# A change to a kernel

A Trainium2 kernel in Tile for eight cores. Each change is traced through the code before it is run; then its result is given, and at the end why.

## The inputs

From the reference program:

~~~python
kernel_name = 'mk_decoder_preln_d1_seqx_r8_ae37d6'
~~~

The reference program's inputs, by name, type and shape, before any split over the cores:

~~~text
x: bfloat16 [32, 64, 512]
ctx_4096: bfloat16 [32, 64, 512]
L0_attn_qkv_w: bfloat16 [12288, 512]
L0_attn_out_w: bfloat16 [512, 4096]
L0_attn_gate_w: bfloat16 [4096, 512]
L0_attn_norm_w: bfloat16 [4096]
L0_xattn_Wq: bfloat16 [64, 64]
L0_xattn_bq: bfloat16 [64]
L0_xattn_Wk: bfloat16 [64, 64]
L0_xattn_bk: bfloat16 [64]
L0_xattn_Wv: bfloat16 [64, 64]
L0_xattn_bv: bfloat16 [64]
L0_ffn_identity: bfloat16 [512, 512]
~~~

## The kernel

This version passes the check below.

~~~python
from contextlib import ExitStack
import ml_dtypes
import numpy as np
import concourse.bass as bass
import concourse.tile as tile
from concourse import mybir
BF = mybir.dt.bfloat16
F32 = mybir.dt.float32
ALU = mybir.AluOpType
ACT = mybir.ActivationFunctionType
AX = mybir.AxisListType
GROUPS = [list(range(8))]
ALL = ("core_a", "core_b", "hbm")
NJ = 4
NH = 4
def input_shard_spec():
    return {
        "L0_attn_qkv_w": (ALL, None),
        "L0_attn_gate_w": (ALL, None),
        "L0_attn_out_w": (None, ALL),
        "L0_attn_norm_w": (ALL,),
    }
def _constants():
    heads, layer, n_layers = 32, 1, 32
    base = 1.0 / 2.0 ** (8.0 / heads)
    factor = 1.0 - layer / (n_layers - 1 + 1e-5) + 1e-5
    slope = base ** (np.arange(heads) + 1.0) * factor
    p = np.arange(128)
    same = (p[:, None] // 64) == (p[None, :] // 64)
    diff = p[None, :] - p[:, None]
    keep = same & (diff >= 0)
    mask = np.where(keep[None], np.exp(-slope[:, None, None] * np.maximum(diff, 0)[None]), 0.0)
    mask = mask.reshape(8, NH, 128, 128).transpose(0, 2, 1, 3).reshape(8, 128, NH * 128)
    ident = np.eye(128)
    sel = np.zeros((128, 4, 64))
    for t in range(4):
        for c in range(16):
            sel[c::16, t, 4 * c + t] = 1.0
    twice = np.concatenate([np.eye(128)[:, :64], np.eye(128)[:, :64]], axis=1)
    common = np.concatenate([ident, sel.reshape(128, 256), twice], axis=1)
    return mask.astype(ml_dtypes.bfloat16), common.astype(ml_dtypes.bfloat16)
def kernel(tc, ins, outs):
    nc = tc.nc
    mask_np, common_np = _constants()
    mask_d = nc.inline_tensor(mask_np, name="decay_mask")
    common_d = nc.inline_tensor(common_np, name="ident_sel")
    x, ctx = ins["x"], ins["ctx_4096"]
    qkvw, gw, ow = ins["L0_attn_qkv_w"], ins["L0_attn_gate_w"], ins["L0_attn_out_w"]
    with ExitStack() as es:
        P = es.enter_context(tc.sbuf_pool(name="const", bufs=1))
        W = es.enter_context(tc.sbuf_pool(name="work", bufs=3))
        S = es.enter_context(tc.sbuf_pool(name="small", bufs=4))
        PS = es.enter_context(tc.psum_pool(name="psum", bufs=2))
        es.enter_context(nc.allow_non_contiguous_dma(reason="small parameter vectors"))
        ET = mybir.EngineType
        es.enter_context(tc.manual_schedule(engines={ET.PE, ET.Activation, ET.DVE, ET.SP}))
        common = P.tile([128, 512], BF, name="common")
        ident = common[:, 0:128]
        sel = common[:, 128:384].rearrange("p (t c) -> p t c", t=4)
        twice = common[0:64, 384:512]
        ctxs = P.tile([64, 4, 512], BF, name="ctxs")
        wqk = P.tile([64, 192], BF, name="wqk")
        bqk = P.tile([64, 3], BF, name="bqk")
        uf = P.tile([64, 1], F32, name="uf")
        bvf = P.tile([128, 1], F32, name="bvf")
        bvrow = P.tile([1, 64], BF, name="bvrow")
        xs = [P.tile([128, 4, 512], BF, name=f"xs{j}") for j in range(NJ)]
        xT = [P.tile([128, 4, 4, 128], BF, name=f"xT{j}") for j in range(NJ)]
        wqkT = P.tile([128, 4, 4, 256], BF, name="wqkT")
        wvT = P.tile([128, 4, 512], BF, name="wvT")
        gT = P.tile([128, 4, 512], BF, name="gT")
        oT = P.tile([128, 4, 512], BF, name="oT")
        iT = P.tile([128, 4, 512], BF, name="iT")
        nw = P.tile([128, 4], BF, name="nw")
        nwf = P.tile([128, 4], F32, name="nwf")
        mask = P.tile([128, 4, 128], BF, name="mask")
        xres = P.tile([128, 3, 512], BF, name="xres")
        ones = P.tile([128, 128], BF, name="ones")
        avg = P.tile([128, 128], BF, name="avg")
        mhalf = P.tile([128, 4], F32, name="mhalf")
        amat = P.tile([64, 64], BF, name="amat")
        wvp = P.tile([64, 64], BF, name="wvp")
        wvD = P.tile([128, 128], BF, name="wvD")
        PT = [P.tile([128, 4, 4, 128], BF, name=f"PT{j}") for j in range(NJ)]
        recv01 = P.tile([128, 514], BF, name="recv01")
        recv2 = P.tile([64, 514], BF, name="recv2")
        recv3 = P.tile([128, 4, 514], BF, name="recv3")
        gath01 = P.tile([128, 8, 512], BF, name="gath01")
        gath2 = P.tile([64, 8, 512], BF, name="gath2")
        gath3 = [P.tile([64, 8, 256], BF, name=f"gath3{h}") for h in range(2)]
        res01 = P.tile([128, 512], BF, name="res01")
        res2 = P.tile([64, 512], BF, name="res2")
        res3 = [P.tile([64, 256], BF, name=f"res3{h}") for h in range(2)]
        part = {}
        warm = P.tile([128, 512], BF, name="warm")
        xv = x.rearrange("(j t h) c f -> j (h c) t f", j=4, t=4, h=2)
        nc.scalar.dma_start(out=xs[0][:, 0:2], in_=xv[0][:, 0:2])
        nc.scalar.dma_start(out=xs[0][:, 2:4], in_=xv[0][:, 2:4])
        nc.scalar.dma_start(out=common[:], in_=common_d[:, :])
        nc.vector.memset(warm[:], 0.0)
        nc.vector.memset(ones[:], 1.0)
        nc.vector.memset(mhalf[:], -0.5)
        nc.vector.memset(avg[:], 1.0 / 512.0)
        nc.vector.memset(wvD[:], 0.0)
        nc.scalar.activation(out=nwf[:, 0:1], in_=mhalf[:, 0:1], func=ACT.Silu)
        for i in range(NH):
            nc.sync.dma_start_transpose(out=wvT[:, :, i * 128:(i + 1) * 128],
                                        in_=qkvw[i * 384 + 256:i * 384 + 384, :])
        for i in range(NH):
            nc.sync.dma_start_transpose(out=wqkT[:, :, i, :], in_=qkvw[i * 384:i * 384 + 256, :])
        nc.gpsimd.dma_start(out=mask[:], in_=mask_d[bass.ds(nc.gpsimd.partition_id(), 1), :, :].rearrange("o p (i n) -> (o p) i n", i=4))
        for k, n in enumerate(("L0_xattn_Wq", "L0_xattn_Wk", "L0_xattn_Wv")):
            nc.gpsimd.dma_start(out=wqk[:, k * 64:(k + 1) * 64], in_=ins[n][:, :])
        pid = nc.sync.partition_id()
        nc.sync.dma_start(out=ctxs[:], in_=ctx.rearrange("(j r) c f -> r c j f", j=4)[bass.ds(pid, 1)].rearrange("o c j f -> (o c) j f"))
        nc.sync.dma_start_transpose(out=gT[:], in_=gw[:, :])
        for k, n in enumerate(("L0_xattn_bq", "L0_xattn_bk", "L0_xattn_bv")):
            nc.sync.dma_start(out=bqk[:, k:k + 1], in_=ins[n].rearrange("(p o) -> p o", o=1))
        nc.sync.dma_start(out=xs[1][:], in_=xv[1])
        nc.sync.dma_start(out=nw[:], in_=ins["L0_attn_norm_w"].rearrange("(i p) -> p i", p=128))
        nc.sync.dma_start_transpose(out=oT[:], in_=ow[:, :])
        nc.sync.dma_start(out=xs[2][:], in_=xv[2])
        nc.sync.dma_start(out=xs[3][:], in_=xv[3])
        nc.sync.dma_start_transpose(out=iT[:], in_=ins["L0_ffn_identity"][:, :])
        xrv = x.rearrange("(j r) c f -> r c j f", j=4)[bass.ds(pid, 1)].rearrange("o c j f -> (o c) j f")
        nc.sync.dma_start(out=xres[64:128, 0, :], in_=xrv[:, 1])
        nc.sync.dma_start(out=xres[0:64, 0, :], in_=xrv[:, 0])
        nc.sync.dma_start(out=xres[0:64, 1:3, :], in_=xrv[:, 2:4])
        def warm_up(n, tag="mm", bufs=4):
            ps = PS.tile([128, 512], F32, name="pw", tag=tag, bufs=bufs)
            for k in range(n):
                nc.tensor.matmul(ps[:], lhsT=warm[:, 0:128], rhs=warm[:], start=k == 0, stop=k == n - 1)
        def rstd_of(var_ap, n, p, eps, scale, tag):
            t = S.tile([p, n], F32, name=f"ve_{tag}", tag=f"ve_{tag}")
            nc.vector.tensor_scalar(out=t[:], in0=var_ap, scalar1=scale, scalar2=eps, op0=ALU.mult, op1=ALU.add)
            r = S.tile([p, n], F32, name=f"rs_{tag}", tag=f"rs_{tag}")
            nc.gpsimd.tensor_tensor(out=r[:], in0=t[:], in1=mhalf[0:p, 0:n], op=ALU.pow)
            return r
        lnr = {}
        def ln_stats(j, t0, n):
            mv = S.tile([128, n, 2], F32, name="mv", tag=f"mv{n}")
            st = S.tile([128, n, 6], F32, name="st", tag=f"st{n}")
            for t in range(n):
                nc.vector.bn_stats(out=st[:, t, :], in_=xs[j][:, t0 + t, :])
            for t in range(n):
                nc.vector.bn_aggr(out=mv[:, t, :], in_=st[:, t, :])
            r = rstd_of(mv[:, :, 1], n, 128, 1e-5, 1.0, f"x{n}")
            for t in range(n):
                lnr[j, t0 + t] = (mv[:, t, 0:1], r[:, t:t + 1])
        def ln_apply(j, t, dst):
            m, r = lnr[j, t]
            nc.vector.tensor_scalar(out=dst, in0=xs[j][:, t, :], scalar1=m, scalar2=r, op0=ALU.subtract, op1=ALU.mult)
        def ln_head(t):
            xn = W.tile([128, 512], BF, name="xn", bufs=2)
            ln_apply(0, t, xn[:])
            ps = PS.tile([128, 4, 128], BF, name="pxT", tag="sa", bufs=2)
            for k in range(4):
                nc.tensor.transpose(ps[:, k, :], xn[:, k * 128:(k + 1) * 128], ident)
            nc.scalar.copy(out=xT[0][:, t], in_=ps[:])
        xn4 = {}
        def ln_rows(j, t):
            if t == 0:
                xn4[j] = W.tile([128, 4, 512], BF, name="prob", tag="prob", bufs=2)
            ln_apply(j, t, xn4[j][:, t, :])
            if t == 3:
                nc.sync.dma_start_transpose(out=xT[j][:].rearrange("p t k n -> p (t k) n"),
                                            in_=xn4[j][:].rearrange("p t f -> p (t f)"))
        def xattn_setup():
            tp = PS.tile([64, 132], F32, name="tp", tag="p2", bufs=2)
            nc.tensor.matmul(tp[:, 0:64], lhsT=wqk[:, 0:64], rhs=wqk[:, 64:128], start=True, stop=True)
            nc.tensor.matmul(tp[:, 64:128], lhsT=wqk[:, 128:192], rhs=twice[:, 0:64], start=True, stop=True)
            nc.tensor.matmul(tp[:, 128:129], lhsT=wqk[:, 64:128], rhs=bqk[:, 0:1], start=True, stop=True)
            nc.vector.tensor_copy(out=amat[:], in_=tp[:, 0:64])
            nc.vector.tensor_copy(out=wvp[:], in_=tp[:, 64:128])
            nc.vector.tensor_copy(out=uf[:], in_=tp[:, 128:129])
        def xattn_setup2():
            tp = PS.tile([128, 132], F32, name="tp2", tag="p2", bufs=2)
            nc.tensor.matmul(tp[:, 0:64], lhsT=twice, rhs=wvp[:], start=True, stop=True)
            nc.tensor.matmul(tp[:, 64:65], lhsT=twice, rhs=bqk[:, 2:3], start=True, stop=True)
            nc.tensor.matmul(tp[0:1, 66:130], lhsT=bqk[:, 2:3], rhs=twice[:, 0:64], start=True, stop=True)
            for h in range(2):
                nc.vector.tensor_copy(out=wvD[h * 64:(h + 1) * 64, h * 64:(h + 1) * 64], in_=tp[h * 64:(h + 1) * 64, 0:64])
            nc.vector.tensor_copy(out=bvf[:], in_=tp[:, 64:65])
            nc.vector.tensor_copy(out=bvrow[:], in_=tp[0:1, 66:130])
        qk, prob = {}, {}
        def xattn_qk(j):
            q = W.tile([64, 512], BF, name="xq", bufs=2)
            ps = PS.tile([64, 512], F32, name="pqk", tag="p2", bufs=2)
            nc.tensor.matmul(ps[:], lhsT=amat[:], rhs=ctxs[:, j, :], start=True, stop=True)
            nc.vector.tensor_scalar(out=q[:], in0=ps[:], scalar1=uf[:], scalar2=None, op0=ALU.add)
            qk[j] = q
        def xattn_r(j, t):
            q = qk[j]
            if t == 0:
                prob[j] = (W.tile([128, 4, 512], BF, name="prob", tag="prob", bufs=2),
                           S.tile([128, 4], F32, name="psums"), S.tile([128, 4], F32, name="nmax"))
            pr, sm, nm = prob[j]
            ps = PS.tile([128, 512], F32, name="pR", tag="p2", bufs=2)
            nc.tensor.matmul(ps[:], lhsT=q[:, t * 128:(t + 1) * 128], rhs=ctxs[:, j, :], start=True, stop=True)
            nc.vector.tensor_reduce(out=nm[:, t:t + 1], in_=ps[:], axis=AX.X, op=ALU.max, negate=True)
            nc.scalar.activation(out=pr[:, t, :], in_=ps[:], func=ACT.Exp, bias=nm[:, t:t + 1], accum_out=sm[:, t:t + 1])
        def xattn_scale(j):
            pr, sm, nm = prob[j]
            rc = S.tile([128, 4], F32, name="prec")
            nc.vector.reciprocal(out=rc[:], in_=sm[:])
            for t in range(4):
                nc.vector.tensor_scalar(out=pr[:, t, :], in0=pr[:, t, :], scalar1=rc[:, t:t + 1], scalar2=None, op0=ALU.mult)
            nc.sync.dma_start_transpose(out=PT[j][:].rearrange("p t k n -> p (t k) n"),
                                        in_=pr[:].rearrange("p t f -> p (t f)"))
        qT, kT, gS, vS, GT, SQ, ST = {}, {}, {}, {}, {}, {}, {}
        def proj(j, lhs, func, scale, tag):
            ps = PS.tile([128, 512], F32, name="pj", tag="mm", bufs=4)
            for kk in range(4):
                nc.tensor.matmul(ps[:], lhsT=lhs[:, kk, :], rhs=xT[j][:, :, kk, :], start=kk == 0, stop=kk == 3)
            o = W.tile([128, 512], BF, name=f"o{tag}", tag=f"o{tag}", bufs=4 if tag == "g" else 3)
            nc.scalar.activation(out=o[:], in_=ps[:], func=func, scale=scale)
            return o
        def unit_qk(j, i):
            qT[j, i] = proj(j, wqkT[:, :, i, 0:128], ACT.Silu, 1.0, "q")
            kT[j, i] = proj(j, wqkT[:, :, i, 128:256], ACT.Silu, 1.0, "k")
        def unit_g(j, i):
            gS[j, i] = proj(j, gT[:, :, i * 128:(i + 1) * 128], ACT.Tanh, 0.5, "g")
        def unit_v(j, t):
            ps = PS.tile([128, 512], F32, name="pv", tag="mm", bufs=4)
            for kk in range(4):
                nc.tensor.matmul(ps[:], lhsT=xT[j][:, t, kk, :], rhs=wvT[:, kk, :], start=kk == 0, stop=kk == 3)
            o = W.tile([128, 512], BF, name="ov", bufs=7)
            nc.scalar.activation(out=o[:], in_=ps[:], func=ACT.Silu)
            vS[j, t] = o
        def unit_s(j, i):
            ps = PS.tile([128, 4, 128], F32, name="pS", tag="sa")
            for t in range(4):
                sl = slice(t * 128, (t + 1) * 128)
                nc.tensor.matmul(ps[:, t, :], lhsT=kT[j, i][:, sl], rhs=qT[j, i][:, sl], start=True, stop=True)
            o = W.tile([128, 4, 128], BF, name="oS", bufs=4)
            nc.vector.tensor_tensor(out=o[:], in0=ps[:], in1=mask[:, i:i + 1, :].to_broadcast([128, 4, 128]), op=ALU.mult)
            ST[j, i] = o
        def unit_t(j, i):
            ps = PS.tile([128, 512], F32, name="pA", tag="sa")
            for t in range(4):
                nc.tensor.matmul(ps[:, t * 128:(t + 1) * 128], lhsT=vS[j, t][:, i * 128:(i + 1) * 128],
                                 rhs=ST[j, i][:, t, :], start=True, stop=True)
            g = W.tile([128, 512], BF, name="GT", bufs=6)
            sq = W.tile([128, 512], BF, name="SQ", bufs=4)
            nc.vector.scalar_tensor_tensor(out=g[:], in0=gS[j, i][:], scalar=1.0, in1=ps[:], op0=ALU.add, op1=ALU.mult)
            nc.scalar.activation(out=sq[:], in_=ps[:], func=ACT.Square)
            GT[j, i], SQ[j, i] = g, sq
        psO = {}
        def unit_o(j, t, heads=range(NH)):
            if 0 in heads:
                psO[j, t] = PS.tile([128, 512], F32, name="pO", tag="mm", bufs=4)
            ps = psO[j, t]
            for i in heads:
                nc.tensor.matmul(ps[:], lhsT=GT[j, i][:].rearrange("p (n t) -> p t n", t=4)[:, t, :], rhs=oT[:, i, :],
                                 start=i == 0, stop=i == NH - 1)
            if NH - 1 in heads:
                if j < NJ - 1 or t % 2:
                    nc.scalar.copy(out=part[j][:, t, 0:512], in_=ps[:])
                else:
                    nc.vector.tensor_copy(out=part[j][:, t, 0:512], in_=ps[:])
        def unit_ohead(j, i):
            for t in range(4):
                unit_o(j, t, (i,))
        def unit_ss(j):
            nc.vector.memset(part[j][:, :, 513:514], 0.0)
            ps = PS.tile([128, 4, 2], F32, name="pSS", tag="sa")
            for t in range(4):
                for i in range(NH):
                    nc.tensor.matmul(ps[:, t, 0:1], lhsT=SQ[j, i][:].rearrange("p (n t) -> p t n", t=4)[:, t, :], rhs=ones[:, 0:1],
                                     start=i == 0, stop=i == NH - 1)
            nc.vector.tensor_copy(out=part[j][:, :, 512:513], in_=ps[:, :, 0:1])
        cc = [None]
        def reduce_to(j, dst):
            with tc.collective(replica_groups=GROUPS, shared_outs=[dst], shared_ins=[part[j][:]], sems=1) as c:
                inc = c.remote_dma_broadcast_einops(dst, part[j][:], remote_sem=c.sems[0],
                                                    reduce="R (S c) t f -> S (c t) f", op=ALU.add)
                c.wait_inc(c.sems[0], inc, acquire=[dst], acquire_for_writing=[part[j][:]])
        def open_last():
            cc[0] = es.enter_context(tc.collective(
                replica_groups=GROUPS, shared_outs=[t[:] for t in (recv3, gath2, *gath3)], sems=4))
        def exchange():
            c = cc[0]
            inc = c.remote_dma_broadcast_einops(recv3[:], part[3][:], remote_sem=c.sems[0],
                                                rearrange="R (S c) t f -> S (R c) t f")
            c.wait_inc(c.sems[0], inc, acquire=[recv3[:]])
        def gather(c, sem, dst, src):
            inc = c.remote_dma_broadcast_einops(dst, src, remote_sem=sem, repeat="R p f -> S p R f")
            c.wait_inc(sem, inc, acquire=[dst])
        ov = outs[0].rearrange("(j r) c f -> j c r f", j=NJ)
        def store(eng, j, src, sl=slice(0, 512)):
            eng.dma_start(out=ov[j][:, :, sl], in_=src)
        class Rows:
            pass
        def stats(src, n, tag):
            st = S.tile([n, 6], F32, name=f"st_{tag}", tag=f"st_{tag}")
            mv = S.tile([n, 2], F32, name=f"mv_{tag}", tag=f"mv_{tag}")
            nc.vector.bn_stats(out=st[:], in_=src)
            nc.vector.bn_aggr(out=mv[:], in_=st[:])
            return mv, rstd_of(mv[:, 1:2], 1, n, 1e-5, 1.0, tag)
        def transposed(src, n, tag):
            ps = PS.tile([128, 4, n], BF, name="psT", tag="p2", bufs=2)
            for t in range(4):
                nc.tensor.transpose(ps[:, t, :], src[:, t * 128:(t + 1) * 128], ident[0:n, 0:n])
            o = W.tile([128, 4, n], BF, name=tag, tag=f"{tag}{n}", bufs=1)
            nc.scalar.copy(out=o[:], in_=ps[:])
            return o
        def p2_x1(b):
            n = b.n
            rs = rstd_of(b.recv[:, 512:513], 1, n, 1e-5, 1.0 / 4096.0, f"s{n}")
            b.x1 = W.tile([n, 512], BF, name="x1", tag=f"x1{n}", bufs=1)
            nc.vector.scalar_tensor_tensor(out=b.x1[:], in0=b.recv[:, 0:512], scalar=rs[:], in1=b.xres, op0=ALU.mult, op1=ALU.add)
        def p2_tr1(b):
            b.x1T = transposed(b.x1, b.n, "x1T")
            b.mv1, b.r1 = stats(b.x1[:], b.n, f"y{b.n}")
        def p2_attn(b):
            ps = PS.tile([b.n, 512], F32, name="psX", tag="p2", bufs=2)
            for t in range(4):
                for h, j in enumerate(b.js):
                    nc.tensor.matmul(ps[h * 64:(h + 1) * 64, :], lhsT=b.x1T[:, t, h * 64:(h + 1) * 64],
                                     rhs=PT[j][:, :, t, :], start=t == 0, stop=t == 3)
            b.yn = W.tile([b.n, 512], BF, name="yn", tag=f"yn{b.n}", bufs=1)
            nc.vector.tensor_scalar(out=b.yn[:], in0=ps[:], scalar1=b.mv1[:, 0:1], scalar2=b.r1[:], op0=ALU.subtract, op1=ALU.mult)
        def p2_o(b):
            n = b.n
            ps = PS.tile([n, 512], F32, name="psV", tag="p2", bufs=2)
            nc.tensor.matmul(ps[:], lhsT=wvD[0:n, 0:n], rhs=b.yn[:], start=True, stop=True)
            b.x2 = W.tile([n, 512], BF, name="x2", tag=f"x2{n}", bufs=1)
            nc.vector.scalar_tensor_tensor(out=b.x2[:], in0=ps[:], scalar=bvf[0:n, :], in1=b.x1[:], op0=ALU.add, op1=ALU.add)
        def p2_tr2(b):
            b.x2T = transposed(b.x2, b.n, "x2T")
            b.mv2, b.r2 = stats(b.x2[:], b.n, f"z{b.n}")
        def p2_ffn(b):
            ps = PS.tile([b.n, 512], F32, name="psF", tag="p2", bufs=2)
            for t in range(4):
                nc.tensor.matmul(ps[:], lhsT=b.x2T[:, t, :], rhs=iT[:, t, :], start=t == 0, stop=t == 3)
            nc.vector.scalar_tensor_tensor(out=b.res[:], in0=ps[:], scalar=b.r2[:], in1=b.x2[:], op0=ALU.mult, op1=ALU.add)
        def p2_out01(b):
            with tc.collective(replica_groups=GROUPS, shared_outs=[gath01[:]], sems=1) as c:
                gather(c, c.sems[0], gath01[:], b.res[:])
            for h in range(2):
                store(nc.sync, h, gath01[h * 64:(h + 1) * 64])
        def p2_out2(b):
            gather(cc[0], cc[0].sems[1], gath2[:], b.res[:])
            store(nc.sync, 2, gath2[:])
        b01, b2 = Rows(), Rows()
        b01.n, b01.js, b01.recv, b01.xres, b01.res = 128, (0, 1), recv01, xres[:, 0, :], res01
        b2.n, b2.js, b2.recv, b2.xres, b2.res = 64, (2,), recv2, xres[0:64, 1, :], res2
        def tail():
            psS = PS.tile([64, 2], F32, name="psS", tag="p2", bufs=2)
            for t in range(4):
                nc.tensor.matmul(psS[:], lhsT=sel[:, t, :], rhs=recv3[:, t, 512:514], start=t == 0, stop=t == 3)
            ps = PS.tile([64, 512], F32, name="psY", tag="p2", bufs=2)
            for t in range(4):
                nc.tensor.matmul(ps[:], lhsT=sel[:, t, :], rhs=recv3[:, t, 0:512], start=t == 0, stop=t == 3)
            rs = rstd_of(psS[:, 0:1], 1, 64, 1e-5, 1.0 / 4096.0, "s64")
            x1 = W.tile([64, 512], BF, name="x1", tag="x164", bufs=1)
            nc.vector.scalar_tensor_tensor(out=x1[:], in0=ps[:], scalar=rs[:], in1=xres[0:64, 2, :], op0=ALU.mult, op1=ALU.add)
            warm_up(4)
            x1T = transposed(x1, 64, "x1T")
            mv1, r1 = stats(x1[:], 64, "y64")
            psX = PS.tile([64, 512], F32, name="psX2", tag="mm", bufs=4)
            nc.tensor.matmul(psX[:], lhsT=ident[0:64, 0:64], rhs=x1[:], start=True, stop=False)
            psT = PS.tile([128, 4, 64], F32, name="psX2T", tag="sa", bufs=2)
            psA = PS.tile([64, 512], F32, name="psX", tag="p2", bufs=2)
            for t in range(4):
                nc.tensor.matmul(psA[:], lhsT=x1T[:, t, :], rhs=PT[3][:, :, t, :], start=t == 0, stop=t == 3)
            yn = W.tile([64, 512], BF, name="yn", tag="yn64", bufs=1)
            nc.vector.tensor_scalar(out=yn[:], in0=psA[:], scalar1=mv1[:, 0:1], scalar2=r1[:], op0=ALU.subtract, op1=ALU.mult)
            warm_up(3)
            for t in range(4):
                sl = slice(t * 128, (t + 1) * 128)
                nc.tensor.matmul(psT[:, t, :], lhsT=ones[0:1, :], rhs=bvrow[:], start=True, stop=False)
                nc.tensor.matmul(psT[:, t, :], lhsT=x1[:, sl], rhs=ident[0:64, 0:64], start=False, stop=False)
                nc.tensor.matmul(psT[:, t, :], lhsT=yn[:, sl], rhs=wvD[0:64, 0:64], start=False, stop=True)
            nc.tensor.matmul(psX[:], lhsT=wvD[0:64, 0:64], rhs=yn[:], start=False, stop=True)
            x2T = W.tile([128, 4, 64], BF, name="x2T", tag="x2T64", bufs=1)
            nc.scalar.copy(out=x2T[:], in_=psT[:])
            mv2, r2 = stats(psX[:], 64, "z64")
            x2 = W.tile([64, 512], BF, name="x2", tag="x264", bufs=1)
            nc.scalar.activation(out=x2[:], in_=psX[:], func=ACT.Identity, bias=bvf[0:64, :])
            c = cc[0]
            for h in range(2):
                sl = slice(h * 256, (h + 1) * 256)
                psF = PS.tile([64, 256], F32, name="psF", tag="mm", bufs=4)
                for t in range(4):
                    nc.tensor.matmul(psF[:], lhsT=x2T[:, t, :], rhs=iT[:, t, sl], start=t == 0, stop=t == 3)
                nc.vector.scalar_tensor_tensor(out=res3[h][:], in0=psF[:], scalar=r2[:], in1=x2[:, sl], op0=ALU.mult, op1=ALU.add)
                gather(c, c.sems[2 + h], gath3[h][:], res3[h][:])
                store(nc.scalar if h == 0 else nc.sync, 3, gath3[h][:], sl)
        def weights_o():
            nc.vector.tensor_scalar(out=nwf[:], in0=nw[:], scalar1=0.5, scalar2=None, op0=ALU.mult)
            for i in range(NH):
                nc.vector.tensor_scalar(out=oT[:, i, :], in0=oT[:, i, :], scalar1=nwf[:, i:i + 1], scalar2=None, op0=ALU.mult)
        def ffn_setup():
            ps = PS.tile([128, 512], F32, name="psI", tag="p2", bufs=2)
            for t in range(4):
                nc.tensor.matmul(ps[:], lhsT=avg[:], rhs=iT[:, t, :], start=t == 0, stop=t == 3)
            for t in range(4):
                nc.vector.tensor_tensor(out=iT[:, t, :], in0=iT[:, t, :], in1=ps[:], op=ALU.subtract)
        side = {}
        def beside(key, fn, *a):
            side.setdefault(key, []).append((fn, a))
        def step(key, fn, *a):
            fn(*a)
            for f, b in side.get(key, ()):
                f(*b)
        beside((0, "Q1"), ln_stats, 1, 0, 4)
        beside((0, "Q1"), xattn_setup)
        beside((0, "Q2"), ln_rows, 1, 0)
        beside((0, "Q2"), ln_rows, 1, 1)
        beside((0, "Q3"), ln_rows, 1, 2)
        beside((0, "Q3"), ln_rows, 1, 3)
        beside((0, "Q2"), xattn_qk, 0)
        beside((0, "G0"), xattn_setup2)
        beside((0, "Q3"), xattn_qk, 1)
        for j in range(2):
            for n in range(8):
                beside((j, f"G{n // 2}"), xattn_r, 2 * j + n // 4, n % 4)
            beside((j, "G2"), xattn_scale, 2 * j)
            beside((j + 1, "V0"), xattn_scale, 2 * j + 1)
        beside((1, "V1"), weights_o)
        beside((1, "V1"), ln_stats, 2, 0, 4)
        beside((1, "V2"), ln_rows, 2, 0)
        beside((1, "V2"), ln_rows, 2, 1)
        beside((1, "V3"), ln_rows, 2, 2)
        beside((1, "V3"), ln_rows, 2, 3)
        beside((1, "O1"), ln_stats, 3, 0, 4)
        beside((1, "O2"), ln_rows, 3, 0)
        beside((1, "O2"), ln_rows, 3, 1)
        beside((1, "O3"), ln_rows, 3, 2)
        beside((1, "O3"), ln_rows, 3, 3)
        beside((1, "Q2"), xattn_qk, 2)
        beside((1, "Q3"), xattn_qk, 3)
        beside((2, "V1"), ffn_setup)
        beside((2, "V2"), reduce_to, 0, recv01[0:64, :])
        beside((2, "O3"), reduce_to, 1, recv01[64:128, :])
        for fn, key in zip((p2_x1, p2_tr1, p2_attn, p2_o, p2_tr2, p2_ffn, p2_out01),
                           ((2, "Q1"), (2, "Q2"), (2, "Q3"), (2, "G0"), (2, "G1"), (2, "G3"), (3, "V0"))):
            beside(key, fn, b01)
        beside((3, "O3"), reduce_to, 2, recv2[:])
        beside((3, "G0"), open_last)
        for fn, key in zip((p2_x1, p2_tr1, p2_attn, p2_o, p2_tr2, p2_ffn, p2_out2),
                           ((3, "G3"), (3, "Q0"), (3, "Q1"), (3, "Q2"), (3, "Q3"), (3, "H0"), (3, "H0"))):
            beside(key, fn, b2)
        warm_up(12)
        ln_stats(0, 0, 2)
        ln_head(0)
        ln_head(1)
        warm_up(2)
        step((0, "V0"), unit_v, 0, 0)
        ln_stats(0, 2, 2)
        ln_head(2)
        step((0, "V1"), unit_v, 0, 1)
        ln_head(3)
        step((0, "V2"), unit_v, 0, 2)
        step((0, "V3"), unit_v, 0, 3)
        for j in range(NJ):
            if j:
                for t in range(4):
                    step((j, f"V{t}"), unit_v, j, t)
                    if t == 0:
                        unit_t(j - 1, 3)
                part[j - 1] = W.tile([128, 4, 514], BF, name="part", bufs=2)
                for t in range(4):
                    if t == 2:
                        unit_ss(j - 1)
                    step((j, f"O{t}"), unit_o, j - 1, t)
            if j < NJ - 1:
                for i in range(NH):
                    step((j, f"Q{i}"), unit_qk, j, i)
                    if i:
                        unit_s(j, i - 1)
                for i in range(NH):
                    step((j, f"G{i}"), unit_g, j, i)
                    if i == 0:
                        unit_s(j, 3)
                    else:
                        unit_t(j, i - 1)
            else:
                for i in range(NH):
                    step((j, f"G{i}"), unit_g, j, i)
                for i in range(NH):
                    step((j, f"Q{i}"), unit_qk, j, i)
                    if i:
                        unit_s(j, i - 1)
                    if i > 1:
                        unit_t(j, i - 2)
        j = NJ - 1
        part[j] = W.tile([128, 4, 514], BF, name="part", bufs=2)
        step((j, "H0"), unit_ohead, j, 0)
        unit_s(j, 3)
        unit_t(j, 2)
        unit_ohead(j, 1)
        unit_t(j, 3)
        unit_ohead(j, 2)
        unit_ohead(j, 3)
        unit_ss(j)
        exchange()
        warm_up(8)
        tail()
~~~

## The check

Each version is built for the chip and then run in the instruction-level simulator with its race detector on. The run must end, and the outputs must be finite and agree with the reference within bounds. A version can fail by a data race, a semaphore race, a deadlock, NaN or inf, wrong values, a read of memory that it has not written, or a refusal by the build. The simulator fills memory that was never written with NaN and refuses most reads of bytes that still belong to an earlier tile. Tile gives a tile its slot at its first write; tiles of one tag take their slots in the order in which the code first writes them, while other ready work may be reordered; a deadlock over slots is found when the kernel is built. The race detector takes semaphore waits and drains, with what follows from them, as order. Queue order serves between TensorE's matmuls and transposes, except in the row-tile case below; on another engine it does not order a compute instruction's write after an earlier compute instruction's read, whatever the distance. It also counts as data races, when nothing orders them, two engines on one PSUM bank and 32-partition quadrant, reads included; two matmuls from different row tiles of one tiling mode into one bank and quadrant; and two Pool instructions in which different Q7 cores both read or both write the same 16 partitions, the cores being counted from each operand's start partition. A wait on an engine's compute instruction covers its earlier compute instructions. Most reads of SBUF or PSUM bytes last written under another tensor's name are refused, padding included.

## Change 1, to the kernel above

~~~diff
--- before.py
+++ after.py
@@ -94,12 +94,13 @@
         part = {}
         warm = P.tile([128, 512], BF, name="warm")
         xv = x.rearrange("(j t h) c f -> j (h c) t f", j=4, t=4, h=2)
-        nc.scalar.dma_start(out=xs[0][:, 0:2], in_=xv[0][:, 0:2])
+        nc.scalar.dma_start(out=xs[0][:, 0], in_=xv[0][:, 0])
+        nc.sync.dma_start(out=xs[0][:, 1], in_=xv[0][:, 1])
+        nc.gpsimd.dma_start(out=common[:, 0:128], in_=common_d[:, 0:128])
         nc.scalar.dma_start(out=xs[0][:, 2:4], in_=xv[0][:, 2:4])
-        nc.scalar.dma_start(out=common[:], in_=common_d[:, :])
         nc.vector.memset(warm[:], 0.0)
+        nc.vector.memset(mhalf[:], -0.5)
         nc.vector.memset(ones[:], 1.0)
-        nc.vector.memset(mhalf[:], -0.5)
         nc.vector.memset(avg[:], 1.0 / 512.0)
         nc.vector.memset(wvD[:], 0.0)
         nc.scalar.activation(out=nwf[:, 0:1], in_=mhalf[:, 0:1], func=ACT.Silu)
@@ -110,17 +111,18 @@
             nc.sync.dma_start_transpose(out=wqkT[:, :, i, :], in_=qkvw[i * 384:i * 384 + 256, :])
         nc.gpsimd.dma_start(out=mask[:], in_=mask_d[bass.ds(nc.gpsimd.partition_id(), 1), :, :].rearrange("o p (i n) -> (o p) i n", i=4))
         for k, n in enumerate(("L0_xattn_Wq", "L0_xattn_Wk", "L0_xattn_Wv")):
-            nc.gpsimd.dma_start(out=wqk[:, k * 64:(k + 1) * 64], in_=ins[n][:, :])
+            nc.scalar.dma_start(out=wqk[:, k * 64:(k + 1) * 64], in_=ins[n][:, :])
+        nc.scalar.dma_start(out=common[:, 128:512], in_=common_d[:, 128:512])
         pid = nc.sync.partition_id()
+        nc.sync.dma_start(out=xs[1][:], in_=xv[1])
         nc.sync.dma_start(out=ctxs[:], in_=ctx.rearrange("(j r) c f -> r c j f", j=4)[bass.ds(pid, 1)].rearrange("o c j f -> (o c) j f"))
+        for k, n in ((0, "L0_xattn_bq"), (2, "L0_xattn_bv")):
+            nc.sync.dma_start(out=bqk[:, k:k + 1], in_=ins[n].rearrange("(p o) -> p o", o=1))
         nc.sync.dma_start_transpose(out=gT[:], in_=gw[:, :])
-        for k, n in enumerate(("L0_xattn_bq", "L0_xattn_bk", "L0_xattn_bv")):
-            nc.sync.dma_start(out=bqk[:, k:k + 1], in_=ins[n].rearrange("(p o) -> p o", o=1))
-        nc.sync.dma_start(out=xs[1][:], in_=xv[1])
+        nc.sync.dma_start(out=xs[2][:], in_=xv[2])
         nc.sync.dma_start(out=nw[:], in_=ins["L0_attn_norm_w"].rearrange("(i p) -> p i", p=128))
+        nc.sync.dma_start(out=xs[3][:], in_=xv[3])
         nc.sync.dma_start_transpose(out=oT[:], in_=ow[:, :])
-        nc.sync.dma_start(out=xs[2][:], in_=xv[2])
-        nc.sync.dma_start(out=xs[3][:], in_=xv[3])
         nc.sync.dma_start_transpose(out=iT[:], in_=ins["L0_ffn_identity"][:, :])
         xrv = x.rearrange("(j r) c f -> r c j f", j=4)[bass.ds(pid, 1)].rearrange("o c j f -> (o c) j f")
         nc.sync.dma_start(out=xres[64:128, 0, :], in_=xrv[:, 1])
@@ -160,7 +162,7 @@
         xn4 = {}
         def ln_rows(j, t):
             if t == 0:
-                xn4[j] = W.tile([128, 4, 512], BF, name="prob", tag="prob", bufs=2)
+                xn4[j] = W.tile([128, 4, 512], BF, name="xn4", bufs=2)
             ln_apply(j, t, xn4[j][:, t, :])
             if t == 3:
                 nc.sync.dma_start_transpose(out=xT[j][:].rearrange("p t k n -> p (t k) n"),
@@ -184,7 +186,7 @@
             nc.vector.tensor_copy(out=bvrow[:], in_=tp[0:1, 66:130])
         qk, prob = {}, {}
         def xattn_qk(j):
-            q = W.tile([64, 512], BF, name="xq", bufs=2)
+            q = W.tile([64, 512], BF, name="xq", bufs=3)
             ps = PS.tile([64, 512], F32, name="pqk", tag="p2", bufs=2)
             nc.tensor.matmul(ps[:], lhsT=amat[:], rhs=ctxs[:, j, :], start=True, stop=True)
             nc.vector.tensor_scalar(out=q[:], in0=ps[:], scalar1=uf[:], scalar2=None, op0=ALU.add)
@@ -220,10 +222,22 @@
             kT[j, i] = proj(j, wqkT[:, :, i, 128:256], ACT.Silu, 1.0, "k")
         def unit_g(j, i):
             gS[j, i] = proj(j, gT[:, :, i * 128:(i + 1) * 128], ACT.Tanh, 0.5, "g")
+        psV = {}
+        def v_half(j, t, h):
+            if h == 0:
+                psV[j, t] = PS.tile([128, 512], F32, name="pv", tag="mm", bufs=4)
+            sl = slice(h * 256, (h + 1) * 256)
+            for kk in range(4):
+                nc.tensor.matmul(psV[j, t][:, sl], lhsT=xT[j][:, t, kk, :], rhs=wvT[:, kk, sl], start=kk == 0, stop=kk == 3)
+            if h == 1:
+                v_done(j, t)
         def unit_v(j, t):
-            ps = PS.tile([128, 512], F32, name="pv", tag="mm", bufs=4)
+            psV[j, t] = PS.tile([128, 512], F32, name="pv", tag="mm", bufs=4)
             for kk in range(4):
-                nc.tensor.matmul(ps[:], lhsT=xT[j][:, t, kk, :], rhs=wvT[:, kk, :], start=kk == 0, stop=kk == 3)
+                nc.tensor.matmul(psV[j, t][:], lhsT=xT[j][:, t, kk, :], rhs=wvT[:, kk, :], start=kk == 0, stop=kk == 3)
+            v_done(j, t)
+        def v_done(j, t):
+            ps = psV[j, t]
             o = W.tile([128, 512], BF, name="ov", bufs=7)
             nc.scalar.activation(out=o[:], in_=ps[:], func=ACT.Silu)
             vS[j, t] = o
@@ -254,7 +268,7 @@
                 nc.tensor.matmul(ps[:], lhsT=GT[j, i][:].rearrange("p (n t) -> p t n", t=4)[:, t, :], rhs=oT[:, i, :],
                                  start=i == 0, stop=i == NH - 1)
             if NH - 1 in heads:
-                if j < NJ - 1 or t % 2:
+                if j in (1, 2) or t % 2:
                     nc.scalar.copy(out=part[j][:, t, 0:512], in_=ps[:])
                 else:
                     nc.vector.tensor_copy(out=part[j][:, t, 0:512], in_=ps[:])
@@ -404,53 +418,52 @@
             fn(*a)
             for f, b in side.get(key, ()):
                 f(*b)
-        beside((0, "Q1"), ln_stats, 1, 0, 4)
+        beside((0, "Q0"), ln_stats, 1, 0, 4)
         beside((0, "Q1"), xattn_setup)
-        beside((0, "Q2"), ln_rows, 1, 0)
-        beside((0, "Q2"), ln_rows, 1, 1)
-        beside((0, "Q3"), ln_rows, 1, 2)
-        beside((0, "Q3"), ln_rows, 1, 3)
-        beside((0, "Q2"), xattn_qk, 0)
-        beside((0, "G0"), xattn_setup2)
-        beside((0, "Q3"), xattn_qk, 1)
-        for j in range(2):
-            for n in range(8):
-                beside((j, f"G{n // 2}"), xattn_r, 2 * j + n // 4, n % 4)
-            beside((j, "G2"), xattn_scale, 2 * j)
-            beside((j + 1, "V0"), xattn_scale, 2 * j + 1)
+        for t in range(4):
+            beside((0, f"Q{1 + t // 2}"), ln_rows, 1, t)
+        beside((0, "Q3"), xattn_setup2)
+        beside((0, "Q3"), xattn_qk, 0)
+        beside((0, "G0"), xattn_qk, 1)
+        rs = [(j, t) for j in range(4) for t in range(4)]
+        slots = [(0, "G1")] * 2 + [(0, "G2")] * 2 + [(0, "G3")] * 2
+        slots += [(1, "G0")] * 2 + [(1, f"O{t}") for t in (0, 0, 1, 1, 2, 2, 3, 3)]
+        for (j, t), key in zip(rs, slots):
+            beside(key, xattn_r, j, t)
+            if t == 3:
+                beside(key, xattn_scale, j)
+        beside((0, "G2"), ln_stats, 2, 0, 4)
+        for t in range(4):
+            beside((0, "G3") if t < 2 else (1, "V0"), ln_rows, 2, t)
         beside((1, "V1"), weights_o)
-        beside((1, "V1"), ln_stats, 2, 0, 4)
-        beside((1, "V2"), ln_rows, 2, 0)
-        beside((1, "V2"), ln_rows, 2, 1)
-        beside((1, "V3"), ln_rows, 2, 2)
-        beside((1, "V3"), ln_rows, 2, 3)
-        beside((1, "O1"), ln_stats, 3, 0, 4)
-        beside((1, "O2"), ln_rows, 3, 0)
-        beside((1, "O2"), ln_rows, 3, 1)
-        beside((1, "O3"), ln_rows, 3, 2)
-        beside((1, "O3"), ln_rows, 3, 3)
-        beside((1, "Q2"), xattn_qk, 2)
+        beside((1, "V2"), ln_stats, 3, 0, 4)
+        for t in range(4):
+            beside((1, f"Q{t // 2}"), ln_rows, 3, t)
+        beside((1, "Q1"), xattn_qk, 2)
         beside((1, "Q3"), xattn_qk, 3)
-        beside((2, "V1"), ffn_setup)
         beside((2, "V2"), reduce_to, 0, recv01[0:64, :])
         beside((2, "O3"), reduce_to, 1, recv01[64:128, :])
+        beside((2, "Q0"), ffn_setup)
         for fn, key in zip((p2_x1, p2_tr1, p2_attn, p2_o, p2_tr2, p2_ffn, p2_out01),
-                           ((2, "Q1"), (2, "Q2"), (2, "Q3"), (2, "G0"), (2, "G1"), (2, "G3"), (3, "V0"))):
+                           ((2, "Q3"), (2, "G0"), (2, "G1"), (2, "G2"), (2, "G3"), (3, "V1"), (3, "V2"))):
             beside(key, fn, b01)
         beside((3, "O3"), reduce_to, 2, recv2[:])
         beside((3, "G0"), open_last)
         for fn, key in zip((p2_x1, p2_tr1, p2_attn, p2_o, p2_tr2, p2_ffn, p2_out2),
-                           ((3, "G3"), (3, "Q0"), (3, "Q1"), (3, "Q2"), (3, "Q3"), (3, "H0"), (3, "H0"))):
+                           ((3, "G3"), (3, "Q1"), (3, "Q2"), (3, "Q3"), (3, "H0"), (3, "H1"), (3, "H1"))):
             beside(key, fn, b2)
-        warm_up(12)
-        ln_stats(0, 0, 2)
+        warm_up(10)
+        ln_stats(0, 0, 1)
+        ln_stats(0, 1, 1)
         ln_head(0)
+        ln_stats(0, 2, 1)
         ln_head(1)
-        warm_up(2)
-        step((0, "V0"), unit_v, 0, 0)
-        ln_stats(0, 2, 2)
+        v_half(0, 0, 0)
+        ln_stats(0, 3, 1)
+        v_half(0, 1, 0)
         ln_head(2)
-        step((0, "V1"), unit_v, 0, 1)
+        v_half(0, 0, 1)
+        v_half(0, 1, 1)
         ln_head(3)
         step((0, "V2"), unit_v, 0, 2)
         step((0, "V3"), unit_v, 0, 3)
@@ -461,6 +474,7 @@
                     if t == 0:
                         unit_t(j - 1, 3)
                 part[j - 1] = W.tile([128, 4, 514], BF, name="part", bufs=2)
+            if j > 1:
                 for t in range(4):
                     if t == 2:
                         unit_ss(j - 1)
@@ -476,6 +490,10 @@
                         unit_s(j, 3)
                     else:
                         unit_t(j, i - 1)
+                    if j == 1:
+                        if i == 0:
+                            unit_ss(0)
+                        step((j, f"O{i}"), unit_o, 0, i)
             else:
                 for i in range(NH):
                     step((j, f"G{i}"), unit_g, j, i)
@@ -490,7 +508,7 @@
         step((j, "H0"), unit_ohead, j, 0)
         unit_s(j, 3)
         unit_t(j, 2)
-        unit_ohead(j, 1)
+        step((j, "H1"), unit_ohead, j, 1)
         unit_t(j, 3)
         unit_ohead(j, 2)
         unit_ohead(j, 3)
~~~

### Trace

1. Hunks in order.
 - Loads: `xs[0]` is split over the scalar and sync queues; `common` is split into columns 0:128 (gpsimd) and 128:512 (scalar); `wqk` moves to scalar; the `L0_xattn_bk` load disappears; `xs[1..3]` and `bqk` move on sync; two memsets swap.
 - `ln_rows`: own tag `xn4`, bufs 2. `xq` goes from 2 to 3.
 - `unit_v` is split into `v_half`/`v_done`, tag `mm`.
 - `unit_o`: batch 0 copies on DVE for even t.
 - Side schedule: keys move; batch-0 `O` steps and `unit_ss(0)` move into the j=1 G loop.
 - Prologue: `ln_stats` with n=1, interleaved halves. A new step `(3, "H1")`.

2. Does any read need the missing `bqk[:, 1:2]`? The readers are `rhs=bqk[:, 0:1]`, `rhs=bqk[:, 2:3]` and `lhsT=bqk[:, 2:3]`. The loop `((0, "L0_xattn_bq"), (2, "L0_xattn_bv"))` writes exactly columns 0 and 2. Column 1 has no reader.

3. `common`: `ident` is 0:128, `sel` 128:384, `twice` 384:512. The two DMAs cover 0:512 and no read precedes them in code. For `xs[0]`, slots 0, 1 and 2:4 are each written once before `ln_stats(0, t, 1)`. Plain DMAs may come from SP, ACT or Pool, and every transposing DMA is still on `nc.sync`, so no second transpose stream appears, which is the silent-corruption case in the Trainium skill's "DMA: Bandwidth & Descriptors".

4. Space. Const tiles: about 119.2 KB plus a few hundred bytes. Work tags: `xn` 2048, `prob` 8192, `xn4` 8192, `xq` 3072, q/k 6144, g 4096, `ov` 7168, `oS` 4096, `GT` 6144, `SQ` 4096, `part` 8224, p2 tiles about 9200; about 70.7 KB. That is near 190 KB plus a few KB of small tiles, against about 213 KB usable. PSUM stays at 4 + 2 + 2 = 8 banks.

5. Prologue. `mv1`, `st1`, `ve_x1`, `rs_x1` have 4 buffers, and batch 0 makes exactly 4 of each. `mv[:, :, 1]` is [128, 1] for n=1 and matches `mhalf[0:p, 0:1]`. PE order: transposes 0, 1, `v_half(0,0,0)`, `v_half(0,1,0)`, transposes 2, `v_half(0,0,1)`, `v_half(0,1,1)`, transposes 3. `xT[0][:, t]` is copied by ACT before each use. `xn` has 2 slots; t=2 waits for the transposes of t=0, which are earlier on PE.

6. Does the second half's `start=True` spoil the first? It clears the written-bits of the whole bank, by the Trainium skill's "PSUM — Partial Sum Buffer", but not the data. Half 0 has run all four `kk` before half 1 starts, so nothing more accumulates into columns 0:256. The two open `psV` tiles sit in different `mm` banks. ACT reads only in `v_done`, after half 1. Clean.

7. Are all `beside` keys still stepped? `(0,"V0")` and `(0,"V1")` lose their steps, and no entry uses them. `(1,"O0..3")` is stepped by `step((j, f"O{i}"), unit_o, 0, i)` at j=1. `(2,"O3")` and `(3,"O3")` stay under `if j > 1`. `(3,"H1")` is added. All are reached.

8. Attention. `slots` has 6 + 2 + 8 = 16 entries, equal to `rs`. Trips: r(0,0),(0,1) at (0,G1); r(1,2),(1,3) and scale(1) at (1,G0); r(3,2),(3,3) and scale(3) at (1,O3). `xattn_qk` 0 is at (0,Q3) after `xattn_setup` at (0,Q1); 1 at (0,G0); 2 at (1,Q1); 3 at (1,Q3). The fourth `xq` needs the first's slot, free after r(0,3) at (0,G2). `prob` cycles two slots, each freed by its transpose.

9. LayerNorm rows. Batch 1: stats (0,Q0), rows Q1, Q2, before `unit_v(1,0)`. Batch 2: stats (0,G2), rows (0,G3) and (1,V0). Batch 3: stats (1,V2), rows (1,Q0), (1,Q1). The third `xn4` tile waits for the first's transpose, queued during batch 0.

10. Batch 0 output inside the j=1 G loop. `weights_o` at (1,V1) precedes it, and `part[0]` is set at j=1. `SQ` has 4 slots: `unit_ss(0)` runs at i=0, before `unit_t(1,0)` writes the fifth `SQ` at i=1. `GT` has 6 slots: GT(0,0..3), GT(1,0), GT(1,1) fill them. At i=3, `unit_t(1,2)` wants the seventh, but GT(0,0) is read last by `unit_o(0,3)`, which comes later in code. Is this a cycle?

11. Test. The DVE write of GT(1,2) stalls until the PE matmuls of `unit_o(0,3)`. Those follow the `pA(1,2)` matmuls on PE, whose inputs `vS` and `ST(1,2)` are earlier, and whose `sa` slot belonged to pA(1,0), consumed earlier. `unit_o(0,3)` needs an `mm` slot: the order is pO1, g2, pO2, g3, pO3, so it takes pO1's, drained by ACT (`t % 2` is 1). ACT work before that needs no later DVE result; `Square` of unit_t(1,2) uses SQ(0,2)'s slot, already free. So PE reaches `unit_o(0,3)` without DVE, GT(0,0) is released, and DVE goes on. It is a stall, not a cycle, given per-engine order; the scheduling of manual engines is not printed, so a small risk stays.

12. Batch-0 copies: even t goes to DVE, odd t to ACT, from different banks into disjoint `part` columns. `unit_ss(0)` writes columns 512:514, so all 514 are written before `reduce_to(0)` at (2,V2). `part[2]` reuses part[0]'s slot after that reduce.

13. Second phase, rows 0 and 1: reduces at (2,V2) and (2,O3), then `ffn_setup` at (2,Q0), `p2_x1` at (2,Q3), attention at (2,G1) with PT[0] and PT[1] ready, `p2_ffn` at (3,V1) after `ffn_setup` rewrote `iT`, and gather at (3,V2). That collective closes before `reduce_to(2)` at (3,O3) and `open_last` at (3,G0). The order of collectives is kept.

14. Row 2: x1 (3,G3), tr1 Q1, attention Q2, o Q3, tr2 H0, ffn and gather H1. At j=3 the G loop precedes Q, so the order holds. During H0 to the last `unit_ohead` all four `mm` banks are held by pO tiles; the p2 work there uses `p2` only, and `unit_s`/`unit_t` use `sa`. Single-buffer tags `x164`, `yn64`, `x264`, `x2T64` are next written in `tail`, after all row-2 readers. The gather on `sems[1]` still precedes `exchange` on `sems[0]`.

15. Weighing. No unwritten read, bank conflict or unmatched key was found. The riskiest access is the seventh `GT` write, closed by `unit_o(0, 3)` depending on no DVE work behind it. The forecast is a pass, with a slot deadlock as the main remaining doubt.

Verdict before the run: it passes the check (chance of passing: 80 in 100).

### Result

The version passed the check.

## Why change 1 passed

A near version deadlocked:

~~~text
concourse.bass_interp.DeadlockException: Deadlock detected!
Tile xq_681 (needed by I-684, InstTensorScalarPtr from kernel.py::192) is waiting for a slot of tag 'xq' (without tag= or offset=, a tile's tag is its name) of pool 'work' (bufs=2); all of that tag's slots are held by xq_428, xq_635.
Tile pR_703 (needed by I-704, InstMatmult from kernel.py::201) is waiting for a slot of tag 'p2' of pool 'psum' (bufs=2); all of that tag's slots are held by pR_699, pqk_682.
If the tiles on a line above must be live at the same time, raise bufs= for their tag or give some of them another tag.
[cut]
~~~

From that version to this one:

~~~diff
--- before.py
+++ after.py
@@ -187,5 +187,5 @@
         qk, prob = {}, {}
         def xattn_qk(j):
-            q = W.tile([64, 512], BF, name="xq", bufs=2)
+            q = W.tile([64, 512], BF, name="xq", bufs=3)
             ps = PS.tile([64, 512], F32, name="pqk", tag="p2", bufs=2)
             nc.tensor.matmul(ps[:], lhsT=amat[:], rhs=ctxs[:, j, :], start=True, stop=True)
~~~

The tightest place is `q = W.tile([64, 512], BF, name="xq", bufs=3)` under the new schedule. `slots` now puts `xattn_r(1, 2)` and `xattn_r(1, 3)` at `(1, "G0")`, after `xattn_qk(3)` at `(1, "Q3")`, so batch 1's `q` is still to be read when batch 3's is first written. With three slots that fourth tile takes batch 0's, last read by `xattn_r(0, 3)` at `(0, "G2")`, which is earlier.

With `bufs=2` the fourth tile needs batch 1's slot. The message shows this: `xq_681` waits while `xq_428` and `xq_635` (likely batches 1 and 2) hold the tag. Releasing `xq_428` needs the matmul of `pR_703`, likely `xattn_r(1, 3)`. Its `p2` slots are held by `pqk_682`, read by the stalled `I-684`, and `pR_699`, whose `tensor_reduce` stands behind `I-684` on VectorE. The ring closes in the build, so nothing reaches a chip.

The rule comes from the message and the slot order of the check: a tile waits for its tag's slot at first write, and a release that itself waits on that write never comes.

In the original kernel all eight `xattn_r` calls for batches 0 and 1 lay in `(0, "G0")` to `(0, "G3")`, before `xattn_qk(2)`, so two slots sufficed.

The trace in hindsight. The step that decided it is step 8: it placed the sixteen `xattn_r` calls and closed the `xq` count with "needs the first's slot, free after r(0,3) at (0,G2)", which holds for three slots. It did not say that two slots would fail. Step 11 left a doubt about scheduling on the manual engines and rested on per-engine order; the passing build settles that the seventh `GT` write is no cycle. It also settles the slot deadlock named in step 15 for this version.

To carry over. When readers of a rotating tile are moved later past the writers of the same tag, count the tiles still unread at each first write, and check whether the wait stalls the engine that must also free the PSUM slots those readers need.
